# A change to a kernel

A Trainium2 kernel in raw Bass. Each change is traced through the code before it is run; then its result is given, and at the end why.

## The inputs

The reference program's inputs, by name, type and shape:

~~~text
x: float32 [32, 128, 128]
cond_1024: float32 [32, 128]
L0_cond_W_z: float32 [128, 128]
L0_cond_U_z: float32 [128, 128]
L0_cond_C_z: float32 [128, 128]
L0_cond_b_z: float32 [128]
L0_cond_W_r: float32 [128, 128]
L0_cond_U_r: float32 [128, 128]
L0_cond_C_r: float32 [128, 128]
L0_cond_b_r: float32 [128]
L0_cond_W: float32 [128, 128]
L0_cond_U: float32 [128, 128]
L0_cond_C: float32 [128, 128]
L0_cond_b: float32 [128]
L0_attn_W_in: float32 [128, 648]
L0_attn_conv_w: float32 [384, 16]
L0_attn_conv_b: float32 [384]
L0_attn_dt_bias: float32 [8]
L0_attn_A_log: float32 [8]
L0_attn_D: float32 [8]
L0_attn_init_states: float32 [8, 32, 64]
L0_attn_norm_w: float32 [256]
L0_attn_W_out: float32 [256, 128]
L0_attn_W_nl: float32 [128, 128]
L0_attn_b_nl: float32 [128]
L0_cond2_WQ_w: float32 [128, 1024]
L0_cond2_WQ_b: float32 [1024]
L0_cond2_WK_w: float32 [128, 1024]
L0_cond2_WK_b: float32 [1024]
L0_cond2_WV_w: float32 [128, 1024]
L0_cond2_WV_b: float32 [1024]
L0_cond2_WO_w: float32 [1024, 128]
L0_cond2_WO_b: float32 [128]
L0_ffn_router_kernel_DE: float32 [128, 8]
L0_ffn_kernel_gating_EDF: float32 [8, 128, 256]
L0_ffn_kernel_up_EDF: float32 [8, 128, 256]
L0_ffn_kernel_down_EFD: float32 [8, 256, 128]
L1_cond_Wx: float32 [128, 512]
L1_cond_Wh: float32 [128, 512]
L1_cond_b: float32 [512]
L1_attn_wq: float32 [128, 128]
L1_attn_bq: float32 [128]
L1_attn_wk: float32 [128, 128]
L1_attn_bk: float32 [128]
L1_attn_wv: float32 [128, 128]
L1_attn_bv: float32 [128]
L1_attn_wo: float32 [128, 128]
L1_attn_bo: float32 [128]
L1_attn_rel_bias: float32 [32, 16]
L1_cond2_Wx: float32 [128, 512]
L1_cond2_Wh: float32 [128, 512]
L1_cond2_b: float32 [512]
L1_ffn_sw1: float32 [128, 256]
L1_ffn_sw2: float32 [128, 256]
L1_ffn_sw3: float32 [256, 128]
L1_ffn_ew1: float32 [8, 128, 256]
L1_ffn_ew2: float32 [8, 128, 256]
L1_ffn_ew3: float32 [8, 256, 128]
L1_ffn_rw: float32 [128, 8]
L1_ffn_rb: float32 [8]
~~~

## The kernel

This version passes the check below. Parts that the changes do not touch are left out, as marked.

~~~python
import concourse.bass as bass
from concourse import mybir
from contextlib import ExitStack
import struct
F32 = mybir.dt.float32
F32R = mybir.dt.float32r
BF16 = mybir.dt.bfloat16
ALU = mybir.AluOpType
ACT = mybir.ActivationFunctionType
AX = mybir.AxisListType
NB, T, D = 32, 128, 128
class Signals:
    def __init__(self, nc, ctx):
        self.nc, self.ctx = nc, ctx
        self.sems, self.value, self.place = {}, {}, {}
        self.counting = True
    def sem(self, name):
        if name not in self.sems:
            self.sems[name] = self.ctx.enter_context(self.nc.semaphore("s_" + name))
        return self.sems[name]
    def inc(self, name, *key, by=1):
        self.value[name] = self.value.get(name, 0) + by
        if self.counting:
            self.place[(name, *key)] = self.value[name]
        return self.sem(name), by
    def dma(self, name, *key):
        return self.inc(name, *key, by=16)
    def at(self, name, *key):
        if self.counting:
            return self.sem(name), 1
        return self.sem(name), self.place[(name, *key)]
    def emit(self):
        self.counting, self.value = False, {}
class Tally:
    def matmul(self, *a, **k):
        return self
    transpose = activation = tensor_tensor = tensor_scalar = scalar_tensor_tensor = matmul
    tensor_copy = tensor_reduce = reciprocal = memset = affine_select = matmul
    dma_start = wait_ge = then_inc = nop = matmul
def weave(*lanes):
    lanes = [x if isinstance(x, tuple) else (x, 1) for x in lanes]
    while lanes:
        for lane in list(lanes):
            for _ in range(lane[1]):
                try:
                    next(lane[0])
                except StopIteration:
                    lanes.remove(lane)
                    break
def bc(ap, axis, n):
    a = ap.unsqueeze(axis)
    shape = list(a.shape)
    shape[axis] = n
    return a.broadcast_to(shape)
def mm(e, out, lhsT, rhs, start, stop):
    return e.matmul(out, lhsT, rhs, start=start, stop=stop, skip_group_check=True)
def mm3(e, out, a, b, start, stop):
    mm(e, out, a[0], b[0], start, False)
    mm(e, out, a[0], b[1], False, False)
    return mm(e, out, a[1], b[0], False, stop)
def mmh(e, out, o, w, h):
    for j in range(0, 128, 32):
        last = mm(e, out[j:j + 32, o:o + 32], w[:, j:j + 32], h, False, True)
    return last
def act(e, out, in_, func, bias=0.0, scale=1.0):
    return e.activation(out, in_, func, bias=bias, scale=scale)
def stt(e, out, a, s, b, op0, op1):
    return e.scalar_tensor_tensor(out=out, in0=a, scalar=s, in1=b, op0=op0, op1=op1)
def ts(e, out, a, s1, op0, s2=None, op1=None):
    if op1 is None:
        return e.tensor_scalar(out, a, s1, None, op0)
    return e.tensor_scalar(out, a, s1, s2, op0, op1)
def red(e, out, a, op):
    return e.tensor_reduce(out, a, axis=AX.X, op=op)
def sel(e, out, in_, op, fill, base, pattern, cm):
    return e.affine_select(out=out, in_=in_, compare_op=op, fill=fill, base=base, pattern=pattern, channel_multiplier=cm)
def col(v):
    return v.rearrange("(p o) -> p o", o=1)
def flat(t, un):
    return t[:, un[0]:un[0] + len(un), :].rearrange("p b t -> p (b t)")
UNITS = [list(range(i, i + 4)) for i in range(0, NB, 4)]
PAIRS = [list(range(i, i + 2)) for i in range(0, NB, 2)]
GATES = ("L0_cond_W_z", "L0_cond_W_r", "L0_cond_W", "L0_cond_U_z", "L0_cond_U_r", "L0_cond_U",
# ... lines 84 to 93 stand in the diff
APREP_BEAT = 132
def program(nc, I, out):
    with ExitStack() as ctx:
        k = Kernel(nc, ctx, I, out)
        for engine in (k.tensor, k.scalar, k.vector, k.gpsimd, k.sync):
            engine(Tally())
        k.sig.emit()
        block = ctx.enter_context(nc.Block())
        block.tensor(k.tensor)
        block.scalar(k.scalar)
        block.vector(k.vector)
        block.gpsimd(k.gpsimd)
        block.sync(k.sync)
class Kernel:
    def __init__(self, nc, ctx, I, out):
        self.nc, self.ctx, self.I, self.out = nc, ctx, I, out
        self.sig = Signals(nc, ctx)
        self.at, self.inc, self.dma = self.sig.at, self.sig.inc, self.sig.dma
        sb = self.sb
        self.X = sb("X", [128, NB, T])
        self.G = sb("G", [128, NB, T])
        self.bank = [ctx.enter_context(nc.psum_tensor(f"B{i}", [128, 512], F32)) for i in range(8)]
        self.wr = [[sb(f"wr{i}{j}", [128, 768], F32R) for j in range(2)] for i in range(2)]
        self.gr = [[sb(f"gr{i}{j}", [128, 512], F32R) for j in range(2)] for i in range(2)]
        self.hr = [[sb(f"hr{i}{j}", [128, 512], F32R) for j in range(2)] for i in range(4)]
        with nc.sbuf_tensor("work", [128, 74 * 256], F32) as self.work:
            pass
        self.wres = sb("wres", [128, 14, 768], F32R)
        sb("worktail", [128, 74 * 256 - 14 * 768])
        self.catt = sb("catt", [128, 36 * 256])
        self.lay_constants()
        self.lay_gru()
        self.lay_mamba()
        self.lay_cond2()
        self.lay_moe()
        self.lay_lstm()
        self.lay_attn()
    def sb(self, name, shape, dt=F32):
        return self.ctx.enter_context(self.nc.sbuf_tensor(name, shape, dt))
    def area(self, base, shape, dt=F32):
        n = 1
        for s in shape[1:]:
            n *= s
        words = n if dt == F32 else (n + 1) // 2
        t, at = base
        assert at + words <= t.shape[1], (at, words, t.shape)
        base[1] = at + words
        v = t[0:shape[0], at:at + words]
        if dt != F32:
            v = v.bitcast(dt)
        if len(shape) == 3:
            v = v.rearrange("p (a b) -> p a b", b=shape[2])
        elif len(shape) == 4:
            v = v.rearrange("p (a b c) -> p a b c", b=shape[2], c=shape[3])
        return v
    def then(self, e, instruction, name, *key):
        instruction.then_inc(*self.inc(name, *key))
        e.wait_ge(*self.at(name, *key))
    def tensor(self, e):
        self.load_pe(e)
        weave(self.gru_pe(e), self.mprep_pe(e))
        weave(self.conv_pe(e), (self.mdt_pe(e), 2), self.mamba_pe(e, 0), self.mamba_pe(e, 1))
        self.cprep_pe(e)
        weave(self.cond2_pe(e, 0), self.cond2_pe(e, 1))
        self.mix_pe(e, 0)
        self.attn_pe(e)
        self.mix_pe(e, 1)
    def scalar(self, e):
        self.load_act(e)
        weave(self.gru_act(e), self.mprep_act(e))
        weave(self.conv_act(e), (self.mdt_act(e), 2), self.mamba_act(e, 0), self.mamba_act(e, 1))
        self.cprep_act(e)
        weave(self.cond2_act(e, 0), self.cond2_act(e, 1))
        self.mix_act(e, 0)
        self.attn_act(e)
        self.mix_act(e, 1)
    def vector(self, e):
        self.load_dve(e)
        weave(self.gru_dve(e), self.mprep_dve(e))
        weave(self.conv_dve(e), (self.mdt_dve(e), 2), self.mamba_dve(e, 0), self.mamba_dve(e, 1))
# ... lines 174 to 212 left out
        at, inc, then = self.at, self.inc, self.then
# ... lines 214 to 222 left out
        inc, then = self.inc, self.then
# ... lines 224 to 254 left out
        at, inc = self.at, self.inc
# ... lines 256 to 267 left out
    def load_act(self, e):
        at, inc = self.at, self.inc
# ... lines 270 to 273 left out
        act(e, self.condT2[:], self.bank[0][:, 0:32], ACT.Copy, scale=2.0).then_inc(*inc("condT", 2))
# ... lines 275 to 278 left out
        at, inc = self.at, self.inc
# ... lines 280 to 297 left out
        at = self.at
# ... lines 299 to 315 left out
        at, inc, gw = self.at, self.inc, self.gw
# ... lines 317 to 320 left out
        last.then_inc(*inc("gru.cond"))
        e.wait_ge(*at("gru.V", 2))
        e.wait_ge(*at("xin.act", 6))
        e.wait_ge(*at("xin.dve", 7))
        for _ in self.gru_inputs_pe(e, 0):
            pass
        for t in range(T):
            if t % 4 == 0 and t + 4 < T:
                ahead = self.gru_inputs_pe(e, t // 4 + 1)
            BR, BZ = self.gru_banks(t // 4)
            o, oz = (t % 4) * 64, (t % 4) * 32
            hp = self.gh[(t + 1) % 2][:]
            e.wait_ge(*at("gru.h", t - 1))
            mmh(e, BR, o, gw[:, 4, :], hp).then_inc(*inc("gru.r", t))
            mmh(e, BZ, oz, gw[:, 3, :], hp).then_inc(*inc("gru.z", t))
            e.wait_ge(*at("gru.rh", t))
            mmh(e, BR, o + 32, gw[:, 5, :], self.grh[:]).then_inc(*inc("gru.u", t))
            next(ahead, None)
            yield
    def gru_act(self, e):
        at, inc, th = self.at, self.inc, self.gth
        e.wait_ge(*at("gru.cond"))
        for g in range(3):
            act(e, self.gV[:, g, :], self.bank[6][:, g * 32:g * 32 + 32], ACT.Identity,
                bias=self.gb[:, g:g + 1]).then_inc(*inc("gru.V", g))
        for t in range(T):
            BR, BZ = self.gru_banks(t // 4)
            o, oz = (t % 4) * 64, (t % 4) * 32
            e.wait_ge(*at("gru.r", t))
            act(e, th[:, 1, :], BR[:, o:o + 32], ACT.Tanh).then_inc(*inc("gru.tr", t))
            e.wait_ge(*at("gru.z", t))
            act(e, th[:, 0, :], BZ[:, oz:oz + 32], ACT.Tanh).then_inc(*inc("gru.tz", t))
            e.wait_ge(*at("gru.u", t))
            act(e, self.ghh[:], BR[:, o + 32:o + 64], ACT.Tanh).then_inc(*inc("gru.hh", t))
            yield
    def gru_dve(self, e):
        at, inc, then, gw, gb, th = self.at, self.inc, self.then, self.gw, self.gb, self.gth
        e.wait_ge(*at("ld.gates"))
        for i in (0, 1, 3, 4, 5, 6, 7):
            ts(e, gw[:, i, :], gw[:, i, :], 0.5, ALU.mult)
        ts(e, gb[:, 0:2], gb[:, 0:2], 0.5, ALU.mult).then_inc(*inc("gru.w", "w"))
        e.memset(self.gh[1][:], 0.0).then_inc(*inc("gru.h", -1))
        for t in range(T):
            hp, hn = self.gh[(t + 1) % 2][:], self.gh[t % 2][:]
            e.wait_ge(*at("gru.tr", t))
            stt(e, self.grh[:], th[:, 1, :], 1.0, hp, ALU.add, ALU.mult).then_inc(*inc("gru.rh", t))
            e.wait_ge(*at("gru.tz", t))
            then(e, ts(e, self.gz[:], th[:, 0, :], 0.5, ALU.mult, 0.5, ALU.add), "gru.w", "z", t)
            then(e, e.tensor_tensor(self.ga[:], self.gz[:], hp, ALU.mult), "gru.w", "zh", t)
            e.tensor_tensor(self.ga[:], hp, self.ga[:], ALU.subtract).then_inc(*inc("gru.w", "a", t))
            e.wait_ge(*at("gru.hh", t))
            then(e, e.tensor_tensor(self.gzh[:], self.gz[:], self.ghh[:], ALU.mult), "gru.w", "zhh", t)
            if t >= 2:
                e.wait_ge(*at("gru.g", t - 2))
            e.tensor_tensor(hn, self.gzh[:], self.ga[:], ALU.add).then_inc(*inc("gru.h", t))
            yield
    def gru_pool(self, e):
        at, inc = self.at, self.inc
        rest = self.late_constants_pool(e)
        for t in range(T):
            e.wait_ge(*at("gru.h", t))
            e.tensor_copy(self.G[:, :, t], self.gh[t % 2][:]).then_inc(*inc("gru.g", t))
            if t > 4:
                next(rest, None)
            yield
    def lay_mamba(self):
        sb = self.sb
        self.win = sb("win", [128, 648])
        self.wout = sb("wout", [128, 2, 128])
        self.wnl = sb("wnl", [128, 128])
        self.bnl = sb("bnl", [128, 1])
        self.nw = sb("nw", [128, 2])
        self.cw = sb("cw", [128, 3, 16])
        self.cb = sb("cb", [128, 3])
        self.dtb = sb("dtb", [128, 8])
        self.alog = sb("alog", [128, 8])
        self.dcol = sb("dcol", [128, 2])
        self.dg = sb("dg", [128, 2, 128])
        self.h0 = sb("h0", [128, 2, 64])
        self.h0T = sb("h0T", [64, 256])
# ... lines 401 to 407 stand in the diff
        c = [self.catt, 6144]
        self.adt, self.dth, self.ec, self.q1, self.q2, self.q3 = (self.area(c, [128, NB, 8]) for _ in range(6))
        self.mw = []
        for wk in range(2):
            wc = [self.catt, wk * 3072]
            m = {"E": [self.area(wc, [128, 8, 128]) for _ in range(2)], "z": [self.area(wc, [128, 256]) for _ in range(2)]}
            m |= {"xdt": ar(128, 256), "cbm": ar(128, 128), "y4": ar(128, 4, 256), "sq": ar(128, 256),
                  "ss": ar(128, 4), "yT": ar(128, 2, 512), "tm": ar(128, 512)}
            self.mw.append(m)
    def mprep_load(self, e):
        I = self.I
        pairs = [(self.win[:], I["L0_attn_W_in"]),
                 (self.wout[:], I["L0_attn_W_out"].rearrange("(c p) n -> p c n", p=128)),
                 (self.wnl[:], I["L0_attn_W_nl"]),
                 (self.bnl[:], col(I["L0_attn_b_nl"])),
                 (self.cw[:], I["L0_attn_conv_w"].rearrange("(c p) k -> p c k", p=128)),
                 (self.dtb[:], bc(I["L0_attn_dt_bias"], 0, 128)),
                 (self.alog[:], bc(I["L0_attn_A_log"], 0, 128)),
                 (self.h0[:], I["L0_attn_init_states"].rearrange("(c h) q n -> (h q) c n", c=2))]
        for c in range(2):
            pairs.append((self.nw[:, c:c + 1], col(I["L0_attn_norm_w"][c * 128:c * 128 + 128])))
            for j in range(4):
                pairs.append((self.dcol[32 * j:32 * j + 32, c:c + 1],
                              bc(I["L0_attn_D"][4 * c + j:4 * c + j + 1], 0, 32)))
        for c in range(3):
            pairs.append((self.cb[:, c:c + 1], col(I["L0_attn_conv_b"][c * 128:c * 128 + 128])))
        for d, s in pairs:
            e.dma_start(d, s).then_inc(*self.dma("ld.mamba"))
    def mprep_pe(self, e):
        for _ in range(14):
            yield
        e.wait_ge(*self.at("ld.mamba"))
        for c in range(2):
            last = e.transpose(self.bank[1][0:64, c * 128:c * 128 + 128], self.h0[:, c, :], self.ident[:])
        last.then_inc(*self.inc("mprep.h0"))
    def mprep_act(self, e):
        for _ in range(14):
            yield
        e.wait_ge(*self.at("mprep.h0"))
        act(e, self.h0T[:], self.bank[1][0:64, 0:256], ACT.Copy, scale=0.5).then_inc(*self.inc("mprep.act", "h0"))
        act(e, self.alog[:], self.alog[:], ACT.Exp).then_inc(*self.inc("mprep.act", "A"))
    def mprep_dve(self, e):
        at, inc = self.at, self.inc
        for _ in range(8):
            yield
        e.wait_ge(*at("ld.mamba"))
        for c in range(2):
            ts(e, self.wout[:, c, :], self.wout[:, c, :], self.nw[:, c:c + 1], ALU.mult)
        self.then(e, ts(e, self.dcol[:], self.dcol[:], 0.5, ALU.mult), "mprep.dve", "D")
        e.wait_ge(*at("const", "ident"))
        for c in range(2):
            ts(e, self.dg[:, c, :], self.ident[:], self.dcol[:, c:c + 1], ALU.mult)
        for c in range(3):
            for k in range(NT):
                if c + k == 0:
                    e.wait_ge(*at("xt", 7))
                ts(e, self.tap[:, c * NT + k, :], self.ident[:], self.cw[:, c, k:k + 1], ALU.mult)
                if k % 2:
                    yield
        e.wait_ge(*at("mprep.act", "A"))
        ts(e, self.alog[:], self.alog[:], -1.0, ALU.mult).then_inc(*inc("mprep.dve", "A"))
    def mdt_pe(self, e):
        at, B = self.at, self.bank[0]
        e.wait_ge(*at("gru.g", T - 1))
        e.wait_ge(*at("mprep.dve", "A"))
        e.wait_ge(*at("mprep.act", "A"))
        P = B[:, 0:256].rearrange("p (b h) -> p b h", h=8)
        for b in range(NB):
            last = mm(e, P[:, b, :], self.G[:, b, :], self.win[:, 640:648], True, True)
        last.then_inc(*self.inc("mdt.pe", "x"))
        for _ in range(12):
            yield
        e.wait_ge(*at("mdt.dve", "a"))
        e.wait_ge(*at("const", "tri"))
        P2 = B[:, 256:512].rearrange("p (b h) -> p b h", h=8)
        mm(e, P2, self.tri[:], self.adt, True, True).then_inc(*self.inc("mdt.pe", "c"))
    def mdt_act(self, e):
        at = self.at
        e.wait_ge(*at("mdt.dve", "e"))
        act(e, self.q1, self.q1, ACT.Exp).then_inc(*self.inc("mdt.act", "e"))
        for _ in range(12):
            yield
        e.wait_ge(*at("mdt.pe", "c"))
        P2 = self.bank[0][:, 256:512].rearrange("p (b h) -> p b h", h=8)
        act(e, self.ec, P2, ACT.Exp).then_inc(*self.inc("mdt.act", "c"))
    def mdt_dve(self, e):
        at, then = self.at, self.then
        P = self.bank[0][:, 0:256].rearrange("p (b h) -> p b h", h=8)
        x, ex, z, q, a = self.dth, self.q1, self.q2, self.q3, self.adt
        e.wait_ge(*at("mdt.pe", "x"))
        then(e, e.tensor_tensor(x, P, bc(self.dtb[:], 1, NB), ALU.add), "mdt.dve", "x")
        stt(e, ex, x, -1.0, x, ALU.mult, ALU.min).then_inc(*self.inc("mdt.dve", "e"))
        yield
        e.wait_ge(*at("mdt.act", "e"))
        then(e, ts(e, z, ex, 2.0, ALU.add), "mdt.dve", "z2")
        then(e, e.reciprocal(z, z), "mdt.dve", "zr")
        yield
        then(e, e.tensor_tensor(z, z, ex, ALU.mult), "mdt.dve", "z")
        then(e, e.tensor_tensor(ex, z, z, ALU.mult), "mdt.dve", "zz")
        then(e, ts(e, q, ex, 1 / 19, ALU.mult, 1 / 17, ALU.add), "mdt.dve", "q")
        for k in (15, 13, 11, 9, 7, 5, 3, 1):
            then(e, e.tensor_tensor(q, q, ex, ALU.mult), "mdt.dve", "qm", k)
            then(e, ts(e, q, q, 1.0 / k, ALU.add), "mdt.dve", "qa", k)
            yield
        e.tensor_tensor(q, q, z, ALU.mult)
        then(e, ts(e, x, x, 0.0, ALU.max, 0.5, ALU.mult), "mdt.dve", "xp")
        then(e, e.tensor_tensor(x, x, q, ALU.add), "mdt.dve", "dt")
        yield
        then(e, e.tensor_tensor(a, x, bc(self.alog[:], 1, NB), ALU.mult), "mdt.dve", "ah")
        ts(e, a, a, 2.0, ALU.mult).then_inc(*self.inc("mdt.dve", "a"))
        yield
    def conv_pe(self, e):
        at, inc = self.at, self.inc
        BI, BT = self.bank[6], self.bank[7]
        e.wait_ge(*at("gru.g", T - 1))
        e.wait_ge(*at("mprep.dve", "A"))
        n = 0
        for u in range(8):
            for c in range(3):
                X = self.XP[n % 3]
                if n:
                    e.wait_ge(*at("conv.x", n - 1))
                mm(e, BI[:], self.win[:, 256 + c * 128:384 + c * 128], flat(self.G, UNITS[u]), True, True).then_inc(
                    *inc("conv.in", n))
                yield
                e.wait_ge(*at("conv.x", n))
                if n:
                    e.wait_ge(*at("conv.b", n - 1))
                for k in range(NT):
                    last = mm(e, BT[:], self.tap[:, c * NT + k, :], X[:, :, 1 + k:129 + k], k == 0, k == NT - 1)
                last.then_inc(*inc("conv.taps", n))
                for _ in range(3):
                    yield
                n += 1
            yield
    def conv_act(self, e):
        at, inc = self.at, self.inc
        BI, BT = self.bank[6], self.bank[7]
        def tanh(n):
# ... lines 547 to 557 stand in the diff
                    e.wait_ge(*at("conv.acc", n - 3))
                act(e, self.XP[n % 3][:, :, 16:144], BI[:].rearrange("p (b t) -> p b t", b=4), ACT.Copy).then_inc(
# ... lines 560 to 590 stand in the diff
                yield
                if n:
                    silu(n - 1)
                yield
                e.wait_ge(*at("conv.b", n))
                for k in range(NT, 16):
                    for i in range(2):
                        b2 = slice(2 * i, 2 * i + 2)
                        if k > NT:
                            e.wait_ge(*at("conv.acc", n, k - 1, i))
                        last = stt(e, acc[:, b2, :], X[:, b2, 1 + k:129 + k], self.cw[:, c, k:k + 1], acc[:, b2, :],
                                   ALU.mult, ALU.add)
                        last.then_inc(*(inc("conv.acc", n, k, i) if (k, i) != (15, 1) else inc("conv.acc", n)))
# ... lines 604 to 612 stand in the diff
            e.memset(x[:, :, 0:16], 0.0).then_inc(*self.inc("conv.pad"))
        return
        yield
    def mamba_turns(self, wk, i):
        for _ in range(MAMBA_UNIT_TURNS[wk][i]):
            yield
    def mamba_pe(self, e, wk):
        at, inc = self.at, self.inc
        m, pe = self.mw[wk], f"mw{wk}.pe"
        B0, B1, B2 = self.bank[3 * wk:3 * wk + 3]
        def decay(n):
            ef = m["E"][n % 2].rearrange("p h t -> p (h t)")
            b = UNITS[wk + 2 * (n // 4)][n % 4]
            yield
            e.wait_ge(*at(f"mw{wk}.act", "E", n))
            if n and n % 4 == 0:
                e.wait_ge(*at(f"mw{wk}.dve", "zz", n - 1))
            elif n:
                e.wait_ge(*at(f"mw{wk}.dve", "zz", n - 1))
            if n > 4 and n % 4 == 1:
                e.wait_ge(*at(f"mw{wk}.dve", "X", n // 4 - 1))
            mm(e, B1[:], self.low[:], ef[:, 0:512], True, True).then_inc(*inc(pe, "lo", n, 0))
            if n:
                e.wait_ge(*at(f"mw{wk}.dve", "xdt", n - 1))
            mm(e, B2[:], self.low[:], ef[:, 512:1024], True, True).then_inc(*inc(pe, "lo", n, 1))
            yield
            e.wait_ge(*at(f"mw{wk}.act", "ex", n, 0))
            mm(e, B1[:, 0:256], self.G[:, b, :], self.win[:, 0:256], True, True).then_inc(*inc(pe, "z", n))
            yield
        for _ in range(MAMBA_DT_TURNS):
            yield
        e.wait_ge(*at("const", "low"))
        for _ in decay(0):
# ... lines 646 to 652 stand in the diff
            for j in range(4):
                n = 4 * i + j
                t_ = slice(j * 128, j * 128 + 128)
                nxt = decay(n + 1) if n < 15 else iter(())
                e.wait_ge(*at(f"mw{wk}.act", "ex", n, 1))
                if j == 0 and i:
                    e.wait_ge(*at(f"mw{wk}.act", "yT", i - 1, 1))
                mm(e, B2[:, 256:384], cv[0:64, 2, t_], C0[0:64, t_], True, True)
                for c in range(2):
                    last = e.transpose(B2[:, c * 128:c * 128 + 128], cv[:, c, t_], self.ident[:])
                last.then_inc(*inc(pe, "bc", n))
                next(nxt, None)
                yield
                next(nxt, None)
                yield
                if j:
                    e.wait_ge(*at(f"mw{wk}.dve", "y", n - 1))
                elif i:
                    e.wait_ge(*at(f"mw{wk}.dve", "t", i - 1))
                for c in range(2):
                    mm(e, B0[:, c * 128:c * 128 + 128], cv[:, c, t_], self.dg[:, c, :], c == 0, False)
                mm(e, B0[:, 256:512], C0[0:64, t_], self.h0T[:], False, False)
                yield
                next(nxt, None)
                e.wait_ge(*at(f"mw{wk}.dve", "e", n))
                for h in range(8):
                    for r in range(0, 128, 32):
                        last = mm(e, B0[r:r + 32, h * 32:h * 32 + 32], m["E"][n % 2][:, h, r:r + 32],
                                  m["xdt"][:, h * 32:h * 32 + 32], False, True)
                last.then_inc(*inc(pe, "y", n))
                yield
            yield
            yield
            for h in range(2):
                e.wait_ge(*at(f"mw{wk}.dve", "n", i, 2 * h + 1))
                if h:
                    e.wait_ge(*at(f"mw{wk}.act", "yT", i, 0))
                elif n < 15:
                    e.wait_ge(*at(f"mw{wk}.act", "ex", n + 1, 1))
                else:
                    e.wait_ge(*at(f"mw{wk}.dve", "xdt", n))
                for j in (2 * h, 2 * h + 1):
                    for c in range(2):
                        last = e.transpose(B2[:, j % 2 * 256 + c * 128:j % 2 * 256 + c * 128 + 128],
                                           m["y4"][:, j, c * 128:c * 128 + 128], self.ident[:])
                last.then_inc(*inc(pe, "tr", i, h))
            yield
            e.wait_ge(*at(f"mw{wk}.act", "yT", i, 1))
            e.wait_ge(*at(f"mw{wk}.dve", "y", n))
            for c in range(2):
                last = mm(e, B0[:], self.wout[:, c, :], m["yT"][:, c, :], c == 0, c == 1)
            last.then_inc(*inc(pe, "wo", i))
            yield
            for _ in range(2):
                yield
            yield
            e.wait_ge(*at(f"mw{wk}.dve", "t", i))
            if n < 15:
                e.wait_ge(*at(f"mw{wk}.dve", "zz", n + 1))
            mm(e, B1[:], self.wnl[:], m["tm"][:], True, True).then_inc(*inc(pe, "nl", i))
            yield
    def mamba_act(self, e, wk):
        at, inc = self.at, self.inc
        m, pe, dve, me = self.mw[wk], f"mw{wk}.pe", f"mw{wk}.dve", f"mw{wk}.act"
        B0, B1, B2 = self.bank[3 * wk:3 * wk + 3]
        def decay(n):
            ef = m["E"][n % 2].rearrange("p h t -> p (h t)")
            b = UNITS[wk + 2 * (n // 4)][n % 4]
            if n >= 2:
                e.wait_ge(*at(pe, "y", n - 2))
            for h in range(8):
                last = act(e, m["E"][n % 2][:, h, :], self.tri[:], ACT.Copy, scale=self.adt[:, b, h:h + 1])
            last.then_inc(*inc(me, "E", n))
            yield
            for i, B in enumerate((B1, B2)):
                e.wait_ge(*at(pe, "lo", n, i))
                act(e, ef[:, 512 * i:512 * i + 512], B[:], ACT.Exp).then_inc(*inc(me, "ex", n, i))
            yield
            e.wait_ge(*at(pe, "z", n))
            if n >= 2:
                e.wait_ge(*at(dve, "yz", n - 2))
            act(e, m["z"][n % 2], B1[:, 0:256], ACT.Tanh, scale=0.5).then_inc(*inc(me, "z", n))
            yield
        for _ in range(MAMBA_DT_TURNS):
# ... lines 737 to 739 left out
        for _ in decay(0):
# ... lines 741 to 783 left out
    def mamba_dve(self, e, wk):
        at, inc, then = self.at, self.inc, self.then
        m, pe, me, a = self.mw[wk], f"mw{wk}.pe", f"mw{wk}.dve", f"mw{wk}.act"
# ... lines 787 to 794 left out
        for _ in range(MAMBA_DT_TURNS):
            yield
        for _ in decay(0):
# ... lines 798 to 858 left out
    def mamba_pool(self, e, wk):
        for i in range(4):
            ub = UNITS[wk + 2 * i]
            e.wait_ge(*self.at(f"mw{wk}.dve", "X", i))
            e.tensor_tensor(flat(self.X, ub), flat(self.X, ub), flat(self.G, ub), ALU.add).then_inc(
                *self.inc(f"mw{wk}.pool", "X", i))
# ... lines 865 to 871 left out
        ar = lambda *s, dt=F32: self.area(ca, list(s), dt)
# ... lines 873 to 886 left out
        ar = lambda *s, dt=F32: self.area(w, list(s), dt)
# ... lines 888 to 900 left out
    def mamba_end(self, e):
        for wk in range(2):
            e.wait_ge(*self.at(f"mw{wk}.pool", "X", 3))
# ... lines 904 to 925 left out
        at, inc = self.at, self.inc
# ... lines 927 to 959 left out
        at, inc = self.at, self.inc
# ... lines 961 to 978 left out
        at, inc = self.at, self.inc
# ... lines 980 to 1013 left out
        at, inc = self.at, self.inc
# ... lines 1015 to 1090 left out
    def cond2_act(self, e, wk):
        at, inc = self.at, self.inc
# ... lines 1093 to 1098 left out
        for i in range(4):
# ... lines 1100 to 1118 left out
            act(e, m["sc"], m["sc"], ACT.Exp, scale=0.125).then_inc(*inc(a, "e", i))
# ... lines 1120 to 1136 left out
        at, inc, then = self.at, self.inc, self.then
# ... lines 1138 to 1210 left out
        at, inc = self.at, self.inc
# ... lines 1212 to 1249 left out
        ar = lambda *s, dt=F32: self.area(w, list(s), dt)
# ... lines 1251 to 1260 left out
        ar = lambda *s, dt=F32: self.area(c, list(s), dt)
# ... lines 1262 to 1327 left out
        at, dma, E = self.at, self.dma, 8 + li
# ... lines 1329 to 1366 left out
        inc, lw = self.inc, self.lw
# ... lines 1368 to 1375 left out
        at, inc, then = self.at, self.inc, self.then
# ... lines 1377 to 1403 left out
        at, inc = self.at, self.inc
# ... lines 1405 to 1427 left out
    def lstm_gates_act(self, e, li, t):
        B, BO = self.lstm_banks(t // 4)
        e.wait_ge(*self.at("l.pe", "z", li, t))
        act(e, self.lth[:, 0:96], B[:, t % 4 * 96:t % 4 * 96 + 96], ACT.Tanh).then_inc(*self.inc("l.act", "a", li, t))
        e.wait_ge(*self.at("l.pe", "o", li, t))
        act(e, self.lth[:, 128:160], BO[:, t % 4 * 32:t % 4 * 32 + 32], ACT.Tanh).then_inc(*self.inc("l.act", "o", li, t))
    def lstm_cell_act(self, e, li, t):
        e.wait_ge(*self.at("l.dve", "D", li, t))
        act(e, self.ltc[:], self.lth[:, 96:128], ACT.Tanh, scale=0.5).then_inc(*self.inc("l.act", "c", li, t))
    def lstm_step_dve(self, e, li, t):
        at, inc, th, pq = self.at, self.inc, self.lth, self.lpq
# ... lines 1439 to 1441 left out
        self.then(e, stt(e, pq[:], th[:, 0:64], 1.0, th[:, 64:128], ALU.add, ALU.mult), "l.dve", "pq", li, t)
        stt(e, th[:, 96:128], pq[:, 32:64], 0.5, pq[:, 0:32], ALU.mult, ALU.add).then_inc(*inc("l.dve", "D", li, t))
        e.wait_ge(*at("l.act", "c", li, t))
        stt(e, self.G[:, :, t], th[:, 128:160], 1.0, self.ltc[:], ALU.add, ALU.mult).then_inc(*inc("l.dve", "h", li, t))
# ... lines 1446 to 1474 left out
        at, inc, then, R = self.at, self.inc, self.then, self.rt
# ... lines 1476 to 1486 left out
        at, inc, then, R = self.at, self.inc, self.then, self.rt
# ... lines 1488 to 1520 left out
        at, inc, then, R = self.at, self.inc, self.then, self.rt
# ... lines 1522 to 1559 left out
        at, inc, E = self.at, self.inc, 8 + li
# ... lines 1561 to 1608 left out
        for _ in prep:
            pass
    def mix_act(self, e, li):
        at, inc, E = self.at, self.inc, 8 + li
# ... lines 1613 to 1621 left out
        for beat, k, t in self.beats(li):
# ... lines 1623 to 1643 left out
            if k is not None:
# ... lines 1645 to 1647 left out
                act(e, self.sg[k % 2], self.bank[2][:], ACT.Silu, scale=0.5 if li else 1.0).then_inc(*inc("m.act", "si", li, k))
# ... lines 1649 to 1663 left out
        for _ in prep:
            pass
    def mix_dve(self, e, li):
        at, inc, E = self.at, self.inc, 8 + li
# ... lines 1668 to 1733 left out
        for _ in prep:
# ... lines 1735 to 1742 left out
        ar = lambda *s, dt=F32: self.area(ca, list(s), dt)
# ... lines 1744 to 1760 left out
        ar = lambda *s, dt=F32: self.area(w, list(s), dt)
# ... lines 1762 to 1781 left out
        at, inc, B = self.at, self.inc, self.bank[7]
# ... lines 1783 to 1802 left out
        at, inc, B = self.at, self.inc, self.bank[7]
# ... lines 1804 to 1816 left out
        at, inc, then, rel, relb = self.at, self.inc, self.then, self.rel, self.relb
# ... lines 1818 to 1841 left out
        at, inc, bank = self.at, self.inc, self.bank
# ... lines 1843 to 1913 left out
    def attn_act(self, e):
        at, inc = self.at, self.inc
        B2, M0, M1 = self.bank[2:4], self.bank[6], self.bank[7]
        for s, n2, n1, pair in self.attn_slots():
            u = pair(A_PROJ)
            if u is not None:
                e.wait_ge(*at("at.pe", "qk", u))
                for i in range(2):
                    k = dict(bias=self.ab[:, i:i + 1], scale=0.5 * (1.0 if i else 8 ** -0.5))
# ... lines 1923 to 1934 left out
            if u is not None:
# ... lines 1936 to 1942 left out
                for g in range(4):
                    last = act(e, V[:, :, :, g, 8 * g:8 * g + 8], src[:, :, :, g, :], ACT.Copy, scale=0.5)
# ... lines 1945 to 1956 left out
        at, inc, then = self.at, self.inc, self.then
# ... lines 1958 to 2000 left out
        inc, then = self.inc, self.then
# ... lines 2002 to 2018 left out
        at, inc, then = self.at, self.inc, self.then
# ... lines 2020 to 2029 left out
        at, dma = self.at, self.dma
# ... lines 2031 to 2090 left out
~~~

## The check

Each version is built for the chip and then run in the instruction-level simulator with its race detector on. The run must end, and the outputs must be finite and agree with the reference within bounds. A version can fail by a data race, a semaphore race, a deadlock, NaN or inf, wrong values, a read of memory that it has not written, or a refusal by the build. The simulator fills memory that was never written with NaN and refuses most reads of bytes that still belong to an earlier tile.

## Change 1, to the kernel above

~~~diff
--- before.py
+++ after.py
@@ -84,10 +84,10 @@
          "L0_cond_C_z", "L0_cond_C_r", "L0_cond_C")
 EXPERTS = (("L0_ffn_kernel_gating_EDF", "L0_ffn_kernel_up_EDF", "L0_ffn_kernel_down_EFD"),
            ("L1_ffn_ew1", "L1_ffn_ew2", "L1_ffn_ew3"))
-NT = 6
+NT = 5
 CONV_TURNS = 4
 MAMBA_DT_TURNS = 6
-MAMBA_UNIT_TURNS = ((5, 2, 2, 2), (18, 2, 2, 0))
+MAMBA_UNIT_TURNS = ((9, 2, 2, 2), (22, 2, 2, 1))
 A_LEAD, A_PROJ, A_VAL, A_TURN, A_OUT = 14, 26, 6, 5, 11
 MIX_K, MIX_T = (0, 28), (24, 0)
 ROUTE_TURN = 9
@@ -401,7 +401,7 @@
         self.tap = self.area([self.work, 74 * 256 - 3 * NT * 128], [128, 3 * NT, 128])
         w = [self.work, 0]
         ar = lambda *s, dt=F32: self.area(w, list(s), dt)
-        self.cvb = [ar(128, 3, 512) for _ in range(3)]
+        self.cvb = [ar(128, 3, 512) for _ in range(4)]
         self.c0b = [ar(128, 512) for _ in range(3)]
         self.XP = [ar(128, 4, 144) for _ in range(3)]
         self.cth = [ar(128, 512) for _ in range(2)]
@@ -547,11 +547,11 @@
             e.wait_ge(*at("conv.acc", n))
             if n >= 2:
                 e.wait_ge(*at("conv.silu", n - 2))
-            act(e, self.cth[n % 2], self.cvb[n // 3 % 3][:, n % 3, :], ACT.Tanh, scale=0.5).then_inc(*inc("conv.th", n))
+            act(e, self.cth[n % 2], self.cvb[n // 3 % 4][:, n % 3, :], ACT.Tanh, scale=0.5).then_inc(*inc("conv.th", n))
         e.wait_ge(*at("conv.pad"))
         n = 0
         for u in range(8):
-            cv = self.cvb[u % 3]
+            cv = self.cvb[u % 4]
             for c in range(3):
                 e.wait_ge(*at("conv.in", n))
                 if n >= 3:
@@ -560,31 +560,38 @@
                     *inc("conv.x", n))
                 yield
                 e.wait_ge(*at("conv.taps", n))
-                if u >= 3 and c == 0:
-                    e.wait_ge(*at(f"mw{(u - 3) % 2}.pe", "y", (u - 3) // 2 * 4 + 3))
+                if u >= 4 and c == 0:
+                    e.wait_ge(*at(f"mw{u % 2}.pe", "y", (u - 4) // 2 * 4 + 3))
                 act(e, cv[:, c, :], BT[:], ACT.Identity, bias=self.cb[:, c:c + 1]).then_inc(*inc("conv.b", n))
-                if n:
-                    tanh(n - 1)
+                if n >= 2:
+                    tanh(n - 2)
                 for _ in range(3):
                     yield
                 n += 1
-            if u == 7:
-                tanh(n - 1)
-            yield
+            yield
+        yield
+        tanh(n - 2)
+        for _ in range(4):
+            yield
+        tanh(n - 1)
     def conv_dve(self, e):
         at, inc = self.at, self.inc
         def silu(n):
             u, c, th = n // 3, n % 3, self.cth[n % 2]
-            cv, C0 = self.cvb[u % 3], self.c0b[u % 3]
+            cv, C0 = self.cvb[u % 4], self.c0b[u % 3]
             e.wait_ge(*at("conv.th", n))
             if c < 2:
                 stt(e, cv[:, c, :], th, 1.0, cv[:, c, :], ALU.add, ALU.mult).then_inc(*inc("conv.silu", n))
             else:
+                if u >= 3:
+                    e.wait_ge(*at(f"mw{(u - 3) % 2}.pe", "y", (u - 3) // 2 * 4 + 3))
                 stt(e, C0[0:64, :], th[64:128, :], 1.0, cv[64:128, c, :], ALU.add, ALU.mult).then_inc(*inc("conv.silu", "C"))
                 stt(e, cv[0:64, c, :], th[0:64, :], 1.0, cv[0:64, c, :], ALU.add, ALU.mult).then_inc(*inc("conv.silu", n))
+        for _ in range(4):
+            yield
         n = 0
         for u in range(8):
-            cv = self.cvb[u % 3]
+            cv = self.cvb[u % 4]
             for c in range(3):
                 X = self.XP[n % 3]
                 acc = cv[:, c, :].rearrange("p (b t) -> p b t", b=4)
@@ -604,9 +611,9 @@
                     if (k - NT) % CONV_TURNS == CONV_TURNS - 1:
                         yield
                 n += 1
-            if u == 7:
-                silu(n - 1)
-            yield
+            yield
+        silu(n - 1)
+        yield
     def conv_pool(self, e):
         e.wait_ge(*self.at("xt", 7))
         for x in self.XP:
@@ -646,7 +653,7 @@
             yield
         for i in range(4):
             u = wk + 2 * i
-            cv, C0 = self.cvb[u % 3], self.c0b[u % 3]
+            cv, C0 = self.cvb[u % 4], self.c0b[u % 3]
             for _ in self.mamba_turns(wk, i):
                 yield
             e.wait_ge(*at("conv.silu", 3 * u + 2))
~~~

### Trace

**Step 1. Hunks.**
- H1: `NT` 6→5 (shape of `tap`, PE tap count, DVE range `range(NT, 16)`); `MAMBA_UNIT_TURNS` raised (emission order only).
- H2: `cvb` grows from 3 to 4 slots of [128,3,512] in `work`; later `ar` offsets shift.
- H3: ACT `tanh` and `conv_act` index `cvb` mod 4.
- H4: ACT reuse wait becomes `u >= 4`; `tanh` lags two chunks; new ACT tail; `silu` uses `cvb[u % 4]` and gains a `mw*.pe y` wait for `c0b`; `conv_dve` gains four leading yields.
- H5: the last `silu` moves after the loop.
- H6: `mamba_pe` reads `cvb[u % 4]`.

**Step 2. Space in `work` (words per partition).** `tap` starts at 18944 − 3·5·128 = 17024 (before: 16640). Bottom allocations: `cvb` 4·1536 = 6144, `c0b` 1536, `XP` 3·576 = 1728, `cth` 1024; total 10432. Each worker: 256+128+1024+256+4+1024+512 = 3204, twice 6408. Sum 16840 words = 67360 bytes against `tap` at 68096 bytes: 736 bytes free. The hunk lines 401 to 407 hold every other `ar` call printed. No overlap with `tap`; the assert in `area` holds.

**Step 3. Taps with NT = 5.** PE does k = 0..4 with `X[:, :, 1 + k:129 + k]`; DVE does k = 5..15; the highest slice 16:144 fits. `mprep_dve` builds 15 tap matrices from the same `NT`. DVE yields when `(k - NT) % 4 == 3`: k = 8, 12 (before: 9, 13). With the two yields ahead, a chunk is still 4 turns, a unit 13, matching PE (1+3, +1) and ACT (1+3, +1). All sixteen taps are covered once.

**Step 4. Other readers of `cvb`.** `mamba_pe` is re-indexed. The bodies of `mamba_act` (741 to 783) and `mamba_dve` (798 to 858) are left out; no printed line there names `cvb`, and PE moves `cv` into PSUM through transposes and matmuls.

**Step 5. Reuse of a `cvb` slot.** Unit u overwrites the slot of u−4, which belongs to worker (u−4)%2 = u%2, index (u−4)//2. u=4: `mw0.pe y 3`; u=5: `mw1.pe y 3`; u=7: `mw1.pe y 7` (unit 3, i=1, n=7). The `y` increment sits on the last matmul of j=3, after every read of `cv` for that unit; the Trainium skill, "TensorE: Matmul & The Clock Gate", states matmuls end in program order. Writes for c=1,2 follow on ACT behind the same wait. DVE's `silu` on that slot precedes PE's reads through `at("conv.silu", 3 * u + 2)`. The slot is free when written.

**Step 6. Reuse of `c0b` (still 3 slots).** The old ACT wait covered it indirectly; that wait now trails by one unit. The new line in `silu` waits on unit u−3: u=3 → `mw0 y 3`; u=4 → `mw1 y 3`; u=5 → `mw0 y 7`; u=6 → `mw1 y 7`; u=7 → `mw0 y 11` (unit 4, slot 1 = 7%3). PE's last `C0` read, `mm(e, B0[:, 256:512], C0[0:64, t_], ...)`, precedes `y`. Covered by the added wait.

**Step 7. `cth` and the lagged `tanh`.** `tanh(m)` waits `conv.acc m` and `conv.silu m-2`, so `cth[m%2]` has been read. ACT issues tanh(0) at n=2 … tanh(21) at n=23, then the tail with n=24 gives 22 and 23. DVE issues silu(0..22) in the loop, silu(23) after. Cycle? DVE chunk n: silu(n−1) needs th(n−1), issued in ACT chunk n+1 after copy x(n+1) and bias b(n+1). Those need `conv.acc n-2` (done), PE taps(n+1) after `conv.b n`, and acc(n−1), silu(n−3), all earlier on DVE. No cycle within the convolution.

**Step 8. Emission order inside the convolution.** All lanes share each engine's queue, so turns matter; lane order per turn is conv, mdt, mamba0, mamba1. For PE and ACT, chunk (u,c) starts at turn 13u+4c; taps and bias come one turn later. DVE is shifted four: silu(n−1) at 13u+4c+5, accumulation at +6, +7, +8. th(n−1) is at ACT chunk n+1, turn +1: 13u+4c+5 for c<2, equal turn; for c=2 it is 13u+14 against silu at 13u+13, one turn late. That is silu(3u+1), needing th(3u+1) at 13(u+1)+1. Between, ACT runs mamba work of turn 13u+13 and the conv step; DVE has already issued mamba work up to turn 13u+12. A deadlock requires ACT at turn ≤13u+14, or PE up to taps at 13u+14, to wait on DVE work emitted after that `silu` in turn 13u+13. `tanh(3u+1)` needs acc(3u+1), finished at 13u+12: fine. PE mamba steps in turn 13u+13 waiting on DVE steps of the same turn are the remaining risk.

**Step 9. Mamba turns.** PE worker 0: 6 + 3 (decay) + 9 → waits `conv.silu 2` at turn 18. silu(2) is in DVE chunk (1,0): 13+5 = 18, equal. Old: 14 and 13+1 = 14, the same alignment. silu(2) needs th(2), ACT chunk 4 = (1,1), turn 18, after taps(4) on PE at turn 18, in the conv lane ahead of mamba0. Worker 1: 31 = 26+5, likewise. A PE unit takes 4·4+2+1+1+2+1+1 = 24 turns, plus 2: period 26 = two conv units, so worker 0 starts at 18, 44, 70, 96 and worker 1 at 31, 57, 83, 108.

**Step 10. The risky turns 13u+13.** Worker 0 sits at offset 8 and worker 1 at offset 21, or reversed. Offset 8 is j=2's first step: waits `act ex`, runs `decay` to its first yield only. Offset 21 is an empty yield. PE has no DVE wait there. At turn 13u+14 taps come first. ACT's mamba steps at these offsets lie in left-out lines; offset 8 for ACT is undecided from the printed code.

**Step 11. Unit 7 and the tails.** ACT: b(23) at 100, tanh(22) at turn 105, tanh(23) at 109. DVE: silu(22) at 104, acc(23) finishes at 107, silu(23) at 108. PE worker 1 waits `conv.silu 23` at 108, one turn ahead of tanh(23); the old code had the same early start (turn 103 with its 0). Needed: ACT mamba steps at turn 108 not waiting on PE or DVE after their turn-108 stalls. Worker 0 at offset 12 (j=3, n=15): PE's `bc` step precedes worker 1's wait in lane order; `nxt` is empty. ACT's `E`/`ex`/`z` for n=15 were emitted earlier. Worker 1 on ACT is idle in its turns or just starting; ACT's decays run ahead and need `lo` at PE offset 1, emitted for turn 109, after tanh(23). No cycle in printed lines.

**Step 12. The `y` waits in turn order.** y(last) of a unit falls at start+15: unit 0 at 33. The `c0b` wait for u=3 is in silu(11), turn 57; unit 4's y at 85 against silu(23) at 108. The `cvb` wait for u=4 is at 53. All point backwards.

**Step 13. Semaphore values.** `conv.th`, `conv.silu`, `conv.acc` each have one incrementing engine, and `place` is recomputed in the counting pass.

**Step 14. Weighing.** Space fits by 736 bytes; slot reuse, taps and tails close on quoted lines. The riskiest new access is the `C0` write in `silu`, closed by `at(f"mw{(u - 3) % 2}.pe", "y", (u - 3) // 2 * 4 + 3)`. A deadlock through the one-turn inversions is possible through left-out steps and is not shown by printed lines. The forecast is a pass.

Verdict before the run: it passes the check (chance of passing: 70 in 100).

### Result

The version passed the check.

## Why change 1 passed

A near version deadlocked:

~~~text
DeadlockException: Deadlock detected!
simulate(): machine quiescent with 11 timeline(s) still parked — deadlock:
  Core 0: PE waits for DVE, DVE waits for PE.
  Core 0: PE is stuck at I-3781 (EventSemaphore, just before kernel.py:56): s_conv.silu (Sem135) is 30 and must be >= 32. DVE I-27519 (TensorScalarPtr, kernel.py:68) would add 1, but comes 5 instructions after I-27511, where DVE is stuck; 1 more instruction would add to it.
  Core 0: DVE is stuck at I-27511 (TensorTensor, kernel.py:817): s_mw1.pe (Sem134) is 75 and must be >= 76. PE I-3784 (Matmult, kernel.py:669) would add 1, but comes 3 instructions after I-3781, where PE is stuck; 20 more instructions would add to it.
[cut]
~~~

From that version to this one:

~~~diff
--- before.py
+++ after.py
@@ -88,5 +88,5 @@
 CONV_TURNS = 4
 MAMBA_DT_TURNS = 6
-MAMBA_UNIT_TURNS = ((9, 2, 2, 2), (22, 2, 2, 0))
+MAMBA_UNIT_TURNS = ((9, 2, 2, 2), (22, 2, 2, 1))
 A_LEAD, A_PROJ, A_VAL, A_TURN, A_OUT = 14, 26, 6, 5, 11
 MIX_K, MIX_T = (0, 28), (24, 0)
~~~

The tightest place is unit 7, held by the last entry of `MAMBA_UNIT_TURNS`. Each engine runs its woven lanes in one queue, conv lane first, so a wait emitted too early blocks everything behind it; the lane order comes from the code (`weave`).

The four leading yields of `conv_dve` put the tail `silu(n - 1)` at turn 4 + 8·13 = 108. PE worker 1 starts at 6 + 3 + 22 = 31, then 57, 83, and 83 + 24 + 1 = 108, level with that `silu`.

With 0, PE reaches `at("conv.silu", 3 * u + 2)` at turn 107. The message fits: `s_conv.silu` is 30 and must reach 32. It gets 24 chunk increments plus 8 for `"C"`, so 32 is the final value, and 30 lacks the two `stt` of `silu(23)`. DVE is still in worker 1's step of turn 107, I-27511, ahead of I-27519, and waits for `s_mw1.pe` 76. That value comes from I-3784, three instructions behind PE's wait, the transpose at line 669 carrying `inc(pe, "bc", n)` for n = 12: 13·3 increments of `decay`, 12·2 of `bc` and `y`, and 3·4 at the unit ends make the 75 before it. The extra turn puts that DVE step behind `silu(23)`; the loop of `mamba_dve` is left out, but the cycle would remain had that step not moved, and this version passed.

The original kernel also had 0. There `silu(23)` stood inside `if u == 7` at turn 103, level with 14 + 13 + 26 + 26 + 24 = 103. Behaviour on a chip: not run.

The trace in hindsight. Steps 9 and 11 decided it, placing PE's wait and `silu(23)` at turn 108, but step 11 argued from ACT and missed the DVE step that the 1 protects.

Step 8 holds. For each `silu` issued in the loop, the th it needs comes at 13u+9, 13u+14, 13u+18 against 13u+9, 13u+13, 13u+18. The "c=2" case is right; the formula 13u+4c+5 labels the DVE chunk and holds.

False in step 11: "the old code had the same early start". The old `tanh(23)`, `silu(23)` and PE's wait all fell at turn 103.

Steps 4, 10 and 11 rested on left-out mamba lines. The pass settles, in the simulator, the deadlock doubt and unseen `cvb` readers.

To carry over. When a change shifts one woven lane's turns, recount for every unit, the last included, the turn of each consumer's wait against its producer's turn. A consumer one turn early deadlocked here because the producer's engine had a step ahead of the producer that waited on the blocked engine.
